# A change to a kernel

A Trainium2 kernel in raw Bass. Each change is traced through the code before it is run; then its result is given, and at the end why.

## The inputs

From the reference program:

~~~python
kernel_name = 'mk_macaron_d1_jaxref_r8_32f7de'
~~~

The reference program's inputs, by name, type and shape:

~~~text
L0_attn_x: float32 [8, 512, 128]
L0_attn_q_w: float32 [128, 128]
L0_attn_q_b: float32 [128]
L0_attn_kv_w: float32 [128, 256]
L0_attn_kv_b: float32 [256]
L0_attn_o_w: float32 [128, 128]
L0_attn_o_b: float32 [128]
L0_ffn_ln_gamma: float32 [128]
L0_ffn_ln_beta: float32 [128]
L0_ffn_abel_w: float32 [128, 128]
L0_ffn_abel_b: float32 [128]
L0_ffn_moe_gate_w: float32 [128, 8]
L0_ffn_moe_gate_b: float32 [8]
L0_ffn_ew1: float32 [8, 128, 256]
L0_ffn_eb1: float32 [8, 256]
L0_ffn_ew2: float32 [8, 256, 128]
L0_ffn_eb2: float32 [8, 128]
L0_ffn_gens: float32 [3, 128, 128]
L0_ffn_gc_w: float32 [256, 1]
L0_ffn_gc_b: float32 [1]
~~~

## The kernel

This version passes the check below. Parts that the changes do not touch are left out, as marked.

~~~python
from contextlib import ExitStack
import numpy as np
import concourse.bass as bass
from concourse import mybir
FP32 = mybir.dt.float32
FP32R = mybir.dt.float32r
BF16 = mybir.dt.bfloat16
U32 = mybir.dt.uint32
ALU = mybir.AluOpType
ACT = mybir.ActivationFunctionType
AX = mybir.AxisListType
P = 128
BATCH, SEQ, D = 8, 512, 128
NT = SEQ // P
CH = BATCH
NH = 16
HD = D // NH
NG = 4
NQ = NH // NG
# ... lines 20 to 26 left out
SQUARINGS = 18
TAYLOR = 11
BLOCK = NQ * HD
ROW_MAX = 3 * BLOCK
ROW_BIAS = ROW_MAX + 2 * NQ
Q_PARTS = (0, 0, 1)
K_PARTS = (0, 1, 0)
HALF = NG // 2
AT_STATS = 3
AT_OUT, AT_NORMALISE = (5, 7, 9, 11), (6, 8, 10, 12)
AT_Y_T, AT_Y, AT_OUT_PROJECT, AT_NORM, AT_ADD = 13, 14, 15, 14, 17
AT_X_T, AT_X_HIGH, AT_X_LOW = 16, 17, 18
# ... lines 39 to 47 stand in the diff
    for q in range(0, NQ, 2):
        yield "full", q
        yield "mixed", q
# ... lines 51 to 60 stand in the diff
    def __init__(self, sem, per):
        self.sem, self.per = sem, per
    def value(self, item, step=None):
        return item * self.per + (self.per if step is None else step)
class Run:
    def __init__(self, engine, steps, item):
        self.engine, self.steps, self.item, self.done = engine, steps, item, 0
    def step(self, instruction):
        instruction.then_inc(self.steps.sem, 1)
        self.done += 1
    def join(self):
        self.engine.wait_ge(self.steps.sem, self.steps.value(self.item, self.done))
    def join_alone(self, passed):
        self.join()
        self.engine.sem_inc(passed, 1)
    def end(self):
        assert self.done == self.steps.per, (self.done, self.steps.per)
def macaron_block(nc, x, q_w, q_b, k_w, k_b, v_w, v_b, o_w, o_b, ln_gamma, ln_beta, abel_w, abel_b,
# ... lines 79 to 81 left out
    with ctx:
        def sb(name, shape, dt=FP32):
            return ctx.enter_context(nc.sbuf_tensor(name, shape, dt))
        def bank(name, shape=(P, 512), dt=FP32):
            return ctx.enter_context(nc.psum_tensor(name, list(shape), dt))
        def sem(name):
            return ctx.enter_context(nc.semaphore(name))
        x_all = sb("x_all", [P, CH * NT, D])
        ident = sb("ident", [P, P])
# ... lines 91 to 132 left out
        arena = sb("arena", [P, 2 * NQ * PT_W])
        taken = [0]
        def piece(*shape):
# ... lines 136 to 138 left out
            assert taken[0] <= 2 * NQ * PT_W
# ... lines 140 to 146 left out
        bias_k = piece(NQ, SEQ)
        bias_q = piece(NG, SEQ)
# ... lines 149 to 159 left out
        moe = [piece(NT, D) for _ in range(2)]
        skip, diff = piece(NT, D), piece(NT, D)
        w_pad = piece(NT, P)
        dot = piece(NT, D)
        taken[0] = 0
        pT = [piece(NQ, PT_W) for _ in range(2)]
        xh, qf, kf, yn = z, xn, work[:, 2 * SEQ:3 * SEQ], z
        yT = xn.rearrange("p (t d) -> p t d", t=NT)
        x_hi, x_lo, qs, ks = parts[:, 0, :], parts[:, 1, :], parts[:, 2:4, :], parts[:, 0:2, :]
        qT = [sb(f"qT{i}", [P, NG, SEQ], FP32R) for i in range(2)]
        kZ = [sb(f"kZ{i}", [P, NH, SEQ], FP32R) for i in range(2)]
# ... lines 171 to 177 stand in the diff
        oT = sb("oT", [P, NG, SEQ])
        qs_first, ks_first = oT[:, 0:2, :].bitcast(FP32R), oT[:, 2:4, :].bitcast(FP32R)
        rden = [sb(f"rden{i}", [P, NG, NQ]) for i in range(2)]
        o_flat = oT[:, :, :].rearrange("p a b -> p (a b)")
        gen_sb, gen_T, pow2, rot, pow3_T = (
            o_flat[:, i * NROT * P:(i + 1) * NROT * P].rearrange("p (r n) -> p r n", r=NROT) for i in range(5))
        poly, poly2 = (
            work[:, i * NROT * P:(i + 1) * NROT * P].rearrange("p (r n) -> p r n", r=NROT) for i in range(2))
        norm, norm_all, shrink_m = (sb(n, [P, NROT]) for n in ("norm", "norm_all", "shrink_m"))
        over = sb("over", [P, NROT, SQUARINGS])
        shrink = sb("shrink", [P, NROT, SQUARINGS])
# ... lines 189 to 194 left out
        ps_a, ps_b, ps_o, ps_m = [banks[0], banks[1], banks[4]], banks[2:4], banks[5], banks[6:8]
# ... lines 196 to 244 left out
        fdf = Steps(sem("fdf"), 1)
        aln = Steps(sem("aln"), 14)
        pwa = Steps(sem("pwa"), 1)
        atr = Steps(sem("atr"), 1)
        ahi = Steps(sem("ahi"), 1)
        asp = Steps(sem("asp"), 1)
        qpj, kpj, vpj = Steps(sem("qpj"), 1), Steps(sem("kpj"), 1), Steps(sem("vpj"), 1)
        qev, kev, qhi, khi = (Steps(sem(n), 1) for n in ("qev", "kev", "qhi", "khi"))
        vnx = Steps(sem("vnx"), 1)
        qks = Steps(sem("qks"), 2)
        vev = Steps(sem("vev"), 1)
# ... lines 256 to 265 stand in the diff
        oev = Steps(sem("oev"), NG)
        otr = Steps(sem("otr"), NT)
        yno = Steps(sem("yno"), 2 * NT)
        ytr = Steps(sem("ytr"), 1)
        yev = Steps(sem("yev"), 1)
        opj = Steps(sem("opj"), 1)
        xob = Steps(sem("xob"), 1)
        xat = Steps(sem("xat"), 1)
        block = ctx.enter_context(nc.Block())
        def wait(engine, steps, item, step=None):
            engine.wait_ge(steps.sem, steps.value(item, step))
# ... lines 277 to 289 left out
        def xs(b, t=None):
            if isinstance(b, int):
                return x_all[:, NT * b:NT * b + NT, :] if t is None else x_all[:, NT * b + t, :]
            if t is None:
# ... lines 294 to 298 left out
        def _(sp):
            sp.dma_start(gen_sb, gens.rearrange("r p n -> p r n")).then_inc(ld_gen, 16)
            sp.dma_start(consts[:, :], consts_c).then_inc(ld_gen, 16)
            sp.dma_start(ident[:, :], ident_c).then_inc(ld_gen, 16)
            for dst, src in ((small_w[:, W_AB:W_AB + D], abel_w), (small_w[:, W_Q:W_Q + D], q_w),
                             (small_w[:, W_K:W_K + D], k_w), (small_w[:, W_V:W_V + D], v_w), (small_w[:, W_G:W_G + E], moe_gate_w),
                             (wo_sb[:, :], o_w), (w1_in, ew1.rearrange("e p h -> p e h")),
                             (w2_in, ew2.rearrange("e (j p) d -> p e j d", p=P))):
                sp.dma_start(dst, src).then_inc(ld_w, 16)
            sp.dma_start(x_all[:, :, :], x.rearrange("b (t p) d -> p (b t) d", p=P)).then_inc(ld_x, 16)
            def operands(b, u, h):
                if early(b, 1):
                    sp.wait_ge(bias_in, 2 * (1 + NQ))
                    sp.wait_ge(cst, 7)
                else:
                    wait(sp, sbq, b - 2, UNITS * HALF * (h + 1))
                wait(sp, qks, b)
                groups = slice(HALF * h, HALF * (h + 1))
                sp.dma_start(qT[u][ROW_MAX:ROW_MAX + 2 * NQ, groups, :].bitcast(FP32),
                             zeros_max.bitcast(FP32).unsqueeze(1)
                             .to_broadcast([2 * NQ, HALF, SEQ])).then_inc(opd[h].sem, 16)
                q_src, k_src = (qs_first, ks_first) if early(b, 0) else (qs, ks)
                rows_h = P // 2 * h
                for r in range(3):
                    sp.dma_start(qT[u][BLOCK * r:BLOCK * (r + 1), groups, :].bitcast(FP32),
                                 q_src[rows_h:rows_h + P // 2, Q_PARTS[r], :].bitcast(FP32)).then_inc(opd[h].sem, 16)
                    for q in range(NQ):
# ... lines 326 to 342 stand in the diff
                    maxima(b + 1, 1 - u)
            over_batches(sp, batch)
            ov = out.rearrange("b (t p) d -> p (b t) d", p=P)
            with sp.Fori(0, CH) as c:
                wait(sp, fzb, CH + c)
                sp.dma_start(ov[:, bass.ds(NT * c, NT), :], x_all[:, bass.ds(NT * c, NT), :]).then_inc(stored, 16)
            sp.wait_ge(stored, 16 * CH)
        @block.gpsimd
        def _(pool):
            nc.gpsimd.memset(b2_in, 0.0).then_inc(cst, 1)
            nc.gpsimd.memset(mask_qk[:, :, :], 0.0).then_inc(cst, 1)
# ... lines 354 to 375 left out
            for i, (lo, whole, hi) in enumerate(((small_lo[:, :], small_w, small_hi[:, :]),
                                                 (w1_lo[:, :, :], w1_in, w1_hi[:, :, :]))):
                pool.wait_ge(hi_ok, i + 1)
                nc.gpsimd.tensor_tensor(lo, whole, hi.bitcast(FP32), ALU.subtract).then_inc(lo_ok, 1)
            pool.wait_ge(bias_in, 2 * (1 + NQ))
# ... lines 381 to 391 left out
            def ffn(layer):
                def first_norm(g, c, u):
# ... lines 394 to 396 left out
                    nc.gpsimd.tensor_tensor(y[u], xs(c), mv[:, :, 0:1].to_broadcast([P, NT, D]),
                                            ALU.subtract).then_inc(yn1.sem, 1)
                    wait(pool, yn1, g, 1)
                    nc.gpsimd.tensor_tensor(y[u], y[u], rstd[:, 0, :].unsqueeze(2).to_broadcast([P, NT, D]),
                                            ALU.mult).then_inc(yn1.sem, 1)
                def difference(g, u):
# ... lines 403 to 405 left out
                    nc.gpsimd.tensor_tensor(diff, moe[u], ab[u], ALU.subtract).then_inc(fdf.sem, 1)
                def chunk(c, u, first, last):
                    g = CH * layer + c
                    if not first:
# ... lines 410 to 443 left out
            def batch(b, u, first, later):
                if later >= 1:
                    v_place(b + 1, 1 - u)
                if later == 2:
# ... lines 448 to 459 left out
        def _(act):
            def x_high(b):
# ... lines 462 to 464 left out
                elif early(b, 1):
                    wait(act, vpj, b - 1)
                else:
                    for half in opd:
                        wait(act, half, b - 1)
                nc.scalar.activation(x_hi, ps_m[0][:, :], ACT.Copy).then_inc(ahi.sem, 1)
            def q_k(b):
# ... lines 472 to 474 left out
                elif early(b, 2):
# ... lines 476 to 478 left out
                nc.scalar.activation(qf, ps_m[1][:, :], ACT.Identity, bias=cols[:, C_QBS:C_QBS + 1],
# ... lines 480 to 483 left out
                nc.scalar.activation(kf, ps_m[0][:, :], ACT.Identity,
                                     bias=cols[:, C_KB:C_KB + 1]).then_inc(kev.sem, 1)
            def v_k_high(b):
# ... lines 487 to 489 left out
                nc.scalar.activation(v_next[:, :], ps_m[1][:, :], ACT.Copy).then_inc(vnx.sem, 1)
                wait(act, asp, b)
                wait(act, kev, b)
                dst = ks_first if early(b, 0) else ks
                nc.scalar.activation(dst[:, 0, :], kf, ACT.Copy).then_inc(khi.sem, 1)
            def q_high(b):
# ... lines 496 to 499 left out
                nc.scalar.activation(dst[:, 0, :], qf, ACT.Copy).then_inc(qhi.sem, 1)
# ... lines 501 to 510 left out
            for u in range(2):
                nc.scalar.activation(qT[u][:, :, :], bias_q, ACT.Copy).then_inc(bias_in, 1)
                for g in range(NQ):
                    nc.scalar.activation(kZ[u][:, NG * g:NG * g + NG, :], bias_k[:, g:g + 1, :].to_broadcast([P, NG, SEQ]),
                                         ACT.Copy).then_inc(bias_in, 1)
            act.wait_ge(ld_w, LOADS_W * 16)
            nc.scalar.activation(small_hi[:, :], small_w, ACT.Copy).then_inc(hi_ok, 1)
            nc.scalar.activation(w1_hi[:, :, :], w1_in, ACT.Copy).then_inc(hi_ok, 1)
            act.wait_ge(bias_in, 2 * (1 + NQ))
            for q in range(4):
                act.wait_ge(w2T_pe, q + 1)
                nc.scalar.activation(w2_T[:, 2 * q:2 * q + 2, :, :],
                                     banks[4 + q][:, :].rearrange("p (e j d) -> p e j d", e=2, j=NJ),
                                     ACT.Copy).then_inc(w2T_ok, 1)
            act.wait_ge(w2T_pe, 5)
            nc.scalar.activation(b2_T, banks[3][:, 0:P], ACT.Copy).then_inc(w2T_ok, 1)
# ... lines 527 to 538 left out
            def ffn(layer):
# ... lines 540 to 548 left out
                def w_rows(g):
# ... lines 550 to 552 left out
                    nc.scalar.activation(wT[:, :], ps_w[:, :], ACT.Copy).then_inc(wtc.sem, 1)
                def moe_start(g, u):
# ... lines 555 to 557 left out
                    nc.scalar.activation(moe[u], ps_w[:, :].rearrange("p (t d) -> p t d", t=NT),
                                         ACT.Copy).then_inc(moe0.sem, 1)
# ... lines 560 to 571 left out
                def chunk(c, u, first, last):
# ... lines 573 to 580 left out
                    if not first:
# ... lines 582 to 585 left out
                    elif layer == 0:
# ... lines 587 to 603 left out
            def attention():
                def exp_(b, n):
                    t, i = divmod(n, UNITS)
                    kind, q = list(units())[i]
                    wait(act, sbq, b, n + 1)
                    if i == 0 and not (early(b, 0) and t < 2):
                        act.wait_ge(pv.sem, pv.value(b, t - 1))
                    if kind == "full":
                        dst, src = pT[t % 2][:, q, 0:512], score_bank(b, n)[0][:, :]
                    elif kind == "mixed":
                        dst, src = pT[t % 2][:, q, 512:1024], score_bank(b, n)[0][:, :]
                    else:
# ... lines 616 to 626 stand in the diff
                        wait(act, otr, b - 1)
                    else:
                        for half in opd:
                            wait(act, half, 0)
                    nc.scalar.activation(oT[:, t, :], ps_o[:, :], ACT.Copy).then_inc(oev.sem, 1)
                def y_evac(b):
                    wait(act, ytr, b)
                    if isinstance(b, int) and b == BATCH - 1:
                        wait(act, split, CH)
                    elif isinstance(b, int) and b == BATCH - 2:
                        wait(act, qks, BATCH - 1)
                    else:
                        wait(act, qks, b + 2)
                    nc.scalar.activation(yT, ps_m[0][:, :].rearrange("p (t d) -> p t d", t=NT),
                                         ACT.Copy).then_inc(yev.sem, 1)
                def batch(b, u, first, later):
                    for n in range(N_UNITS):
                        exp_(b, n)
                        if n == 2 and not first:
                            o_evac(b - 1, 3)
                        if n == AT_Y and not first:
                            y_evac(b - 1)
                        if later == 2:
                            if n == AT_X_HIGH:
                                x_high(b + 2)
                            if n == AT_QK:
                                q_k(b + 2)
                                q_high(b + 2)
                            if n == AT_V:
# ... lines 656 to 661 stand in the diff
                            xn_(CH)
                x_high(1)
# ... lines 664 to 670 stand in the diff
            ffn(0)
            attention()
            nc.scalar.activation(cols[:, C_TMP:C_TMP + 1], cols[:, C_BETA:C_BETA + 1],
                                 ACT.Gelu).then_inc(gelu_table, 1)
            ffn(1)
        @block.vector
        def _(dve):
            v = nc.vector
            s = Run(dve, set_dve, 0)
            def hand(semaphore):
                s.join()
# ... lines 682 to 685 left out
            s.step(v.tensor_copy(ident_bf[:, :], ident[:, :]))
# ... lines 687 to 692 left out
            s.join()
            s.step(v.tensor_tensor(shrink[:, :, :], over[:, :, :],
                                   consts[:, SQUARINGS:2 * SQUARINGS].unsqueeze(1)
                                   .to_broadcast([P, NROT, SQUARINGS]), ALU.mult))
            s.join()
            s.step(v.tensor_scalar(shrink[:, :, :], shrink[:, :, :], 1.0, None, ALU.add))
            s.join()
            s.step(v.tensor_reduce(shrink_m[:, :], shrink[:, :, :], AX.X, ALU.min))
            s.join()
            for r in range(NROT):
                s.step(v.tensor_scalar(gen_sb[:, r, :], gen_sb[:, r, :], shrink_m[:, r:r + 1], None, ALU.mult))
# ... lines 704 to 707 left out
            identity = ident[:, :].unsqueeze(1).to_broadcast([P, NROT, P])
# ... lines 709 to 719 left out
            def series(dst, k):
                s.step(v.tensor_scalar(poly, gen_sb, fact[k + 1], None, ALU.mult))
                s.join()
                s.step(v.scalar_tensor_tensor(poly, pow2, fact[k + 2], poly, ALU.mult, ALU.add))
                s.join()
                s.step(v.scalar_tensor_tensor(dst, identity, fact[k], poly, ALU.mult, ALU.add))
                s.join()
# ... lines 727 to 737 left out
            s.step(v.tensor_scalar(cols[:, C_QBS:C_QBS + 1], cols[:, C_QB:C_QB + 1], SCALE, None, ALU.mult))
            s.step(v.tensor_scalar(cols[:, C_GCBH:C_GCBH + 1], cols[:, C_GCB:C_GCB + 1], 0.5, None, ALU.mult))
# ... lines 740 to 746 left out
            def fold_rotation():
# ... lines 748 to 753 left out
                s.join()
# ... lines 755 to 759 left out
                s.join()
                s.step(v.scalar_tensor_tensor(b2_rot[:, :], b2_hi[:, :].bitcast(FP32),
                                              consts[:, 2 * SQUARINGS:2 * SQUARINGS + 1], b2_f, ALU.mult, ALU.add))
                dve.wait_ge(lo_ok, 2)
                s.join()
                dve.sem_inc(w_ready, 1)
            def statistics(run, src):
                for t in range(NT):
                    run.step(v.bn_stats(stat[:, t, :], src(t)))
# ... lines 769 to 771 left out
                run.join()
                run.step(v.tensor_scalar(var[:, 0, :], mv[:, :, 1], EPS, None, ALU.add))
                run.step(v.tensor_scalar(var[:, 1, :], mv[:, :, 1], 1.0 + EPS, EPS * EPS, ALU.mult, ALU.add))
            def normalise_tiles(run, src, rs, dst):
                for t in range(NT):
                    run.step(v.tensor_scalar(dst(t), src(t), mv[:, t, 0:1], rs[:, t:t + 1],
                                             ALU.subtract, ALU.mult))
# ... lines 779 to 782 left out
            def attention_norm(b):
                run = Run(dve, aln, b)
                run.done = 10
                if early(b, 0):
                    wait(dve, tr, CH - 1)
                elif early(b, 2):
# ... lines 789 to 793 left out
                run.end()
            def x_low(b):
                wait(dve, ahi, b)
                v.tensor_tensor(x_lo, ps_m[0][:, :], x_hi.bitcast(FP32), ALU.subtract).then_inc(asp.sem, 1)
            def q_k_low(b):
                q_, k_ = (qs_first, ks_first) if early(b, 0) else (qs, ks)
                wait(dve, qhi, b)
                v.tensor_tensor(q_[:, 1, :], qf, q_[:, 0, :].bitcast(FP32), ALU.subtract).then_inc(qks.sem, 1)
                wait(dve, khi, b)
                v.tensor_tensor(k_[:, 1, :], kf, k_[:, 0, :].bitcast(FP32), ALU.subtract).then_inc(qks.sem, 1)
# ... lines 804 to 808 left out
            def norms(g, c):
                run = Run(dve, ln, g)
                run.done = 10
# ... lines 812 to 814 left out
                elif not early(g, 0):
                    wait(dve, tr, g - 1)
                normalise_tiles(run, lambda t: xs(c, t), rstd[:, 1, :], lambda t: z[:, t, :])
                run.end()
            def split_(g, u):
                run = Run(dve, split, g)
                wait(dve, xnf, g)
                if isinstance(g, int) and g == CH:
                    for half in opd:
                        wait(dve, half, BATCH - 1)
                elif not early(g, 1):
                    wait(dve, up, g - 2)
                run.step(v.tensor_copy(xn_hi[u], xn))
                run.join()
                run.step(v.tensor_tensor(xn_lo[u], xn, xn_hi[u].bitcast(FP32), ALU.subtract))
                run.end()
            def top_two(g):
# ... lines 832 to 843 left out
                run.step(v.tensor_tensor(gap[:, :], top[:, :, 0], top[:, :, 1], ALU.subtract))
# ... lines 845 to 851 left out
            def ffn(layer):
                def expert_weights(g, u):
                    run = Run(dve, route, g)
                    run.done = 10
                    run.join()
                    run.step(v.tensor_copy(top_f[:, :, :], top_i[:, :, 0:2]))
                    run.join()
# ... lines 859 to 862 left out
                    run.step(v.tensor_scalar(w12[:, :, 0], th[:, :], 0.5, 0.5, ALU.mult, ALU.add))
                    run.step(v.tensor_scalar(w12[:, :, 1], th[:, :], -0.5, 0.5, ALU.mult, ALU.add))
                    run.join()
                    for k in range(2):
                        run.step(v.tensor_tensor(pick[:, k, :, :], pick[:, k, :, :],
                                                 w12[:, :, k:k + 1].to_broadcast([P, NT, E]), ALU.mult))
                    run.join()
                    run.step(v.tensor_tensor(w_exp[u][:, :, :], pick[:, 0, :, :], pick[:, 1, :, :], ALU.add))
                    run.join()
                    run.step(v.tensor_copy(w_hi[:, :, :], w_exp[u][:, :, :]))
                    run.join()
# ... lines 874 to 878 left out
                    run.step(v.tensor_tensor(w_pad[:, :, E:2 * E], w_exp[u][:, :, :],
                                             w_hi[:, :, :].bitcast(FP32), ALU.subtract))
                    run.step(v.tensor_copy(w_pad[:, :, 2 * E:3 * E], w_hi[:, :, :].bitcast(FP32)))
                    run.end()
                def accumulate(g, u, e):
# ... lines 884 to 888 left out
                    for t in range(NT):
                        v.scalar_tensor_tensor(moe[u][:, t, :], ps_dn[e % 2][:, t * D:(t + 1) * D],
                                               w_exp[u][:, t, e:e + 1], moe[u][:, t, :],
                                               ALU.mult, ALU.add).then_inc(acc.sem, 1)
                def gate_dots(g, src, row, ins, outs, step):
                    run = Run(dve, fza, g)
                    run.done = step
                    if step:
                        wait(dve, acc, g)
                        run.join()
# ... lines 899 to 902 left out
                    for t in range(NT):
                        run.step(v.tensor_tensor_reduce(out=dot[:, t, :], in0=src[:, t, :], in1=rows[:, row:row + D],
                                                        scale=1.0, scalar=ins(t), op0=ALU.mult, op1=ALU.add,
# ... lines 906 to 910 left out
                def finish_skip(g, c):
                    run = Run(dve, fzb, g)
                    wait(dve, fsk, g)
                    run.step(v.scalar_tensor_tensor(xs(c), skip, 0.5, xs(c), ALU.mult, ALU.add))
                def finish_gate(g, c):
                    run = Run(dve, fzb, g)
                    run.done = 1
                    wait(dve, fth, g)
                    run.step(v.tensor_scalar(gate[:, :], thg[:, :], 0.25, 0.25, ALU.mult, ALU.add))
                    wait(dve, fdf, g)
                    run.join()
                    for t in range(NT):
                        run.step(v.scalar_tensor_tensor(xs(c, t), diff[:, t, :], gate[:, t:t + 1], xs(c, t),
                                                        ALU.mult, ALU.add))
                    run.end()
                def chunk(c, u, first, last):
# ... lines 927 to 929 left out
                    elif layer == 0:
# ... lines 931 to 934 left out
                    elif layer == 0:
# ... lines 936 to 939 left out
                    if not first:
                        finish_skip(g - 1, c - 1)
                    accumulate(g, u, 2)
                    if not first:
# ... lines 944 to 971 left out
                    keep_squares(range(12, 15))
                g0 = CH * layer
                expert_weights(g0, 0)
                if layer == 0:
                    keep_squares(range(15, SQUARINGS))
                    fold_rotation()
                over_chunks(dve, chunk)
                finish_skip(g0 + CH - 1, CH - 1)
                finish_gate(g0 + CH - 1, CH - 1)
            def attention():
                def reduce_(b, n):
# ... lines 983 to 990 stand in the diff
                    elif kind == "mixed":
                        v.tensor_reduce(mx[:, 2, q, t:t + 1], src[:, 0:384], AX.X, ALU.max)
                        v.tensor_reduce(mx[:, 0, q, t:t + 1], src[:, 384:512], AX.X, ALU.max).then_inc(red.sem, 1)
# ... lines 994 to 1011 stand in the diff
                    wait(dve, otr, b, i + 1)
                    src = ps_m[i % 2][:, :].rearrange("p (t q c) -> p t q c", t=NG, q=NQ)
                    if i == 0 and isinstance(b, int) and b == BATCH - 1:
                        wait(dve, tr, CH)
                    elif i == 0 and not early(b, 0):
                        wait(dve, ytr, b - 1)
                    run.step(v.reciprocal(rden[i % 2][:, :, :], src[:, :, :, HD]))
                    run.join()
                    run.step(v.tensor_tensor(yn[:, i, :].rearrange("p (q t c) -> p t q c", t=NG, q=NQ),
                                             src[:, :, :, 0:HD],
                                             rden[i % 2][:, :, :].unsqueeze(3).to_broadcast([P, NG, NQ, HD]), ALU.mult))
                def add_out(b):
                    wait(dve, opj, b)
                    wait(dve, xob, b)
                    v.tensor_tensor(xs(b), ps_m[1][:, :].rearrange("p (t d) -> p t d", t=NT), xs(b),
                                    ALU.add).then_inc(xat.sem, 1)
                def batch(b, u, first, later):
                    for n in range(N_UNITS):
                        if not first:
                            if n in AT_NORMALISE:
                                normalise(b - 1, AT_NORMALISE.index(n))
                            if n == AT_ADD:
                                add_out(b - 1)
                        if later == 2:
                            if n == AT_STATS:
                                attention_stats(b + 2)
                            if n == AT_NORM:
                                attention_norm(b + 2)
                            if n == AT_X_LOW:
# ... lines 1041 to 1049 stand in the diff
                            if n == AT_NORM:
                                norms(CH, 0)
                            if n == AT_X_LOW:
                                split_(CH, 0)
                            if n == AT_QK_PROJECT + 1:
# ... lines 1055 to 1070 stand in the diff
                add_out(BATCH - 1)
            ffn(0)
            wait(dve, fzb, CH - 1)
            attention()
            wait(dve, xat, BATCH - 1)
            ffn(1)
        @block.tensor
        def _(pe):
            mm = nc.tensor.matmul
            def split_product(outp, a_hi, a_lo, b_hi, b_lo):
                mm(outp, a_hi, b_hi, start=True, stop=False)
                mm(outp, a_hi, b_lo, start=False, stop=False)
# ... lines 1083 to 1087 left out
            def each_transposed(bank_, src):
                for r in range(NROT):
                    last = nc.tensor.transpose(banks[bank_][:, r * P:(r + 1) * P], src[:, r, :], ident[:, :])
# ... lines 1091 to 1104 left out
            def transpose_w2(q):
                for i in range(4):
                    e, j = 2 * q + i // 2, i % 2
                    last = nc.tensor.transpose(banks[4 + q][:, i * P:(i + 1) * P], w2_in[:, e, j, :], ident[:, :])
                last.then_inc(w2T_pe, 1)
            def transpose_b2():
                pe.wait_ge(ld_pool, 4 * 16)
                nc.tensor.transpose(banks[3][:, 0:P], b2_in, ident[:, :]).then_inc(w2T_pe, 1)
# ... lines 1113 to 1135 left out
            def transpose_x(b):
# ... lines 1137 to 1140 left out
                elif early(b, 1):
                    wait(pe, khi, b - 1)
                elif early(b, 2):
                    wait(pe, mev, b - 2)
                else:
                    wait(pe, yev, b - 3)
                for t in range(NT):
                    last = nc.tensor.transpose(tile(ps_m[0], t), xh[:, t, :], ident[:, :])
                last.then_inc(atr.sem, 1)
            def project_q_k(b):
# ... lines 1151 to 1153 left out
                elif not early(b, 0):
                    wait(pe, vnx, b - 1)
                split_product(ps_m[1][:, :], small_hi[:, W_Q:W_Q + D], small_lo[:, W_Q:W_Q + D],
                              x_hi, x_lo).then_inc(qpj.sem, 1)
                split_product(ps_m[0][:, :], small_hi[:, W_K:W_K + D], small_lo[:, W_K:W_K + D],
                              x_hi, x_lo).then_inc(kpj.sem, 1)
            def project_v(b):
                wait(pe, qev, b)
                for t in range(NT):
                    last = split_product(tile(ps_m[1], t), tile(x_hi, t), tile(x_lo, t),
# ... lines 1164 to 1167 left out
            def transpose_z(g):
                wait(pe, ln, g)
                if at_turn(g):
                    wait(pe, red, BATCH - 1)
                elif not early(g, 0):
                    wait(pe, xnf, g - 1)
                for t in range(NT):
                    last = nc.tensor.transpose(tile(ps_T, t), z[:, t, :], ident[:, :])
                last.then_inc(tr.sem, 1)
            def abel_logits(g, u):
# ... lines 1178 to 1181 left out
                elif not early(g, 0):
# ... lines 1183 to 1188 left out
            def ffn(layer):
                def transpose_w(g):
# ... lines 1191 to 1193 left out
                    elif not early(g, 0):
                        wait(pe, moe0, g - 1)
                    for t in range(NT):
                        last = nc.tensor.transpose(tile(ps_w, t), w_pad[:, t, :], ident[:, :])
# ... lines 1198 to 1213 left out
                def down(g, e):
# ... lines 1215 to 1217 left out
                    elif not (early(g, 0) and e < 2):
# ... lines 1219 to 1224 left out
                def chunk(c, u, first, last):
# ... lines 1226 to 1239 left out
                    elif layer == 0:
# ... lines 1241 to 1269 left out
            def attention():
# ... lines 1271 to 1280 left out
                def scores_for_max(b, u, n):
                    t, i = divmod(n, UNITS)
                    kind, q = list(units())[i]
                    bank_ = ps_a[n % NA]
                    if n % (N_UNITS // 2) == 0:
                        wait(pe, opd[n // (N_UNITS // 2)], b)
                    if n >= NA:
                        wait(pe, red, b, n - NA + 1)
                    elif not early(b, 0):
                        wait(pe, red, b - 1)
                    else:
                        wait(pe, gel, CH - 1)
                        wait(pe, xnf, CH - 1)
                    head = NG * q + t
                    def rows_keys(outp, query_tile, h, keys, start):
                        mm(outp, qT[u][:, t, query_tile * P:(query_tile + 1) * P], kZ[u][:, h, 0:keys],
                           start=start, stop=False, skip_group_check=(kind != "full"))
                    if kind == "full":
                        rows_keys(bank_[:, :], 3, head, 4 * P, True)
                    elif kind == "mixed":
                        rows_keys(bank_[:, 0:3 * P], 2, head, 3 * P, True)
                        rows_keys(bank_[:, 3 * P:4 * P], 0, head, P, False)
                    else:
# ... lines 1304 to 1309 stand in the diff
                        wait(pe, yev, b - 2)
                    else:
# ... lines 1312 to 1324 stand in the diff
                    elif ring == 2:
                        pe.wait_ge(ex.sem, ex.value(b, n - 1))
                    elif n < 2:
                        wait(pe, ex, b - 1)
                    elif n < ring:
                        wait(pe, red, b)
                    else:
                        wait(pe, ex, b, n - ring + 1)
                    head = NG * q + t
                    def keys_rows(outp, block_, h, start):
                        lo = block_ * P
                        mm(outp, kZ[u][:, h, lo:lo + P], qT[u][:, t, lo:SEQ], start=start, stop=False,
# ... lines 1337 to 1339 left out
                    elif kind == "mixed":
                        keys_rows(bank_[:, 0:P], 3, head, True)
                        keys_rows(bank_[:, P:4 * P], 1, head, False)
                    else:
                        keys_rows(bank_[:, 0:2 * P], 2, head, True)
                        keys_rows(bank_[:, 2 * P:4 * P], 2, head + NG, False)
                    masks(bank_, kind, mask_kq, (0, 0, 0)).then_inc(sbq.sem, 1)
                def values(b, u, t, kb):
# ... lines 1348 to 1354 left out
                    for q in range(NQ):
                        n = SEQ - kb * P
                        last = mm(ps_o[32 * q:32 * q + HD + 1, kb * P:SEQ],
                                  vA[u][:, kb, NG * q + t, :], pT[t % 2][:, q, PT_KB[kb]:PT_KB[kb] + n],
# ... lines 1359 to 1361 left out
                def transpose_o(b, i):
                    if i == 0:
# ... lines 1364 to 1367 left out
                        else:
                            wait(pe, mev, b + 1)
                    elif i == 1:
                        if isinstance(b, int) and b == BATCH - 2:
                            wait(pe, xat, b - 1)
                        elif isinstance(b, int) and b == BATCH - 1:
# ... lines 1374 to 1378 left out
                    for t in range(NG):
                        ins = nc.tensor.transpose(tile(ps_m[i % 2], t), oT[:, t, i * P:(i + 1) * P], ident[:, :])
                    ins.then_inc(otr.sem, 1)
                def transpose_y(b):
                    wait(pe, yno, b)
                    for t in range(NT):
                        ins = nc.tensor.transpose(tile(ps_m[0], t), yn[:, t, :], ident[:, :])
                    ins.then_inc(ytr.sem, 1)
                def project_o(b):
                    wait(pe, yev, b)
                    for t in range(NT):
# ... lines 1390 to 1406 stand in the diff
                                values(b - 1, 1 - u, NG - 1, NT // 2 + n)
                            if n in AT_OUT:
                                transpose_o(b - 1, AT_OUT.index(n))
                            if n == AT_Y_T:
                                transpose_y(b - 1)
                            if n == AT_OUT_PROJECT:
                                project_o(b - 1)
                        if t and i in AT_VALUES:
                            values(b, u, t - 1, AT_VALUES.index(i))
                        if later == 2:
                            if n == AT_X_T:
                                transpose_x(b + 2)
                            if n == AT_QK_PROJECT:
                                project_q_k(b + 2)
                            if n == AT_V_PROJECT:
                                project_v(b + 2)
                        if later >= 1 and n == AT_MAX_T:
                            transpose_max(b + 1)
                        if later == 0:
                            if n == AT_X_T:
# ... lines 1427 to 1433 stand in the diff
                        project_q_k(1)
# ... lines 1435 to 1441 stand in the diff
                for i in range(NT):
                    transpose_o(BATCH - 1, i)
                transpose_y(BATCH - 1)
                project_o(BATCH - 1)
            ffn(0)
            attention()
            ffn(1)
_FFN = ["ln_gamma", "ln_beta", "abel_w", "abel_b", "moe_gate_w", "moe_gate_b", "ew1", "eb1", "ew2", "eb2",
        "gens", "gc_w", "gc_b"]
def by_group(a):
    parts = a.reshape(a.shape[:-1] + (NQ, NG // HALF, HALF, HD))
# ... lines 1453 to 1463 left out
def constants():
    f = np.float32
    i = np.arange(SEQ)
    bias_q = np.zeros((P, NG, SEQ), f)
    bias_k = np.zeros((P, NQ, SEQ), f)
    for q in range(NQ):
        row = ROW_BIAS + 3 * q
        for t in range(NG):
            slope = (NG * q + t + 1) / NH
# ... lines 1473 to 1477 left out
        bias_k[ROW_MAX + 2 * q:ROW_MAX + 2 * (q + 1), q] = 1.0
# ... lines 1479 to 1482 left out
    return {"ident": np.eye(P, dtype=f), "bias_q": bias_q, "bias_k": bias_k, "powers": powers}
# ... lines 1484 to 1496 left out
~~~

## The check

Each version is built for the chip and then run in the instruction-level simulator with its race detector on. The run must end, and the outputs must be finite and agree with the reference within bounds. A version can fail by a data race, a semaphore race, a deadlock, NaN or inf, wrong values, a read of memory that it has not written, or a refusal by the build. The simulator fills memory that was never written with NaN and refuses most reads of bytes that still belong to an earlier tile. The race detector takes semaphore waits and drains, with what follows from them, as order. Queue order serves between TensorE's matmuls and transposes, except in the row-tile case below; on another engine it does not order a compute instruction's write after an earlier compute instruction's read, whatever the distance. It also counts as data races, when nothing orders them, two engines on one PSUM bank and 32-partition quadrant, reads included; two matmuls from different row tiles of one tiling mode into one bank and quadrant; and two Pool instructions in which different Q7 cores both read or both write the same 16 partitions, the cores being counted from each operand's start partition. A wait on an engine's compute instruction covers its earlier compute instructions. Most reads of SBUF or PSUM bytes last written under another tensor's name are refused, padding included.

## Change 1, to the kernel above

~~~diff
--- before.py
+++ after.py
@@ -39,9 +39,10 @@
 AT_QK_PROJECT, AT_QK, AT_V_PROJECT, AT_V, AT_LOW = 20, 21, 22, 23, 24
 AT_VALUES = (1, 3, 5, 7)
 AT_MAX_T, AT_MAX = 35, 36
+AT_FIRST_MAX, AT_FIRST_MAX_T, AT_FIRST_MAX_COPY = 13, 14, 15
 UNITS = 10
 N_UNITS = UNITS * NG
-A_SLOTS, A_FIRST = 34, 0
+A_SLOTS = 34
 PT_KB = (0, 640, 1024, 512)
 PT_W = 1280
 def units():
@@ -51,10 +52,11 @@
         yield "full", q + 1
         yield "mixed", q + 1
         yield "pair", q
-def beside(slot):
-    def until(n):
-        return min(N_UNITS, A_FIRST + (N_UNITS - A_FIRST) * n // A_SLOTS)
-    return range(until(slot) if slot else 0, until(slot + 1))
+def beside(slot, b, first):
+    ahead = [(b, n) for n in range(N_UNITS // 2, N_UNITS)] if first else []
+    ahead += [(b + 1, n) for n in range(N_UNITS)]
+    until = [min(len(ahead), len(ahead) * n // A_SLOTS) for n in (slot, slot + 1)]
+    return ahead[until[0]:until[1]]
 def early(item, last):
     return isinstance(item, int) and item <= last
 class Steps:
@@ -171,7 +173,7 @@
         vA = [sb(f"vA{i}", [P, NT, NH, HD + 1]) for i in range(2)]
         mx = sb("mx", [P, NT, NQ, NG])
         mx_h = sb("mx_h", [P, NT, NQ, NG], FP32R)
-        mx2 = sb("mx2", [P, NT, NQ, 2, NG])
+        mx2 = sb("mx2", [P, NT, NG // HALF, NQ, 2, HALF])
         mT_zero = sb("mT_zero", [32 + 2 * NQ, SEQ], FP32R)
         mT, zeros_max = mT_zero[0:32, :], mT_zero[32:32 + 2 * NQ, :]
         v_next = sb("v_next", [P, SEQ])
@@ -256,10 +258,10 @@
         opd = [Steps(sem(f"opd{h}"), 16 * (3 + 3 * NQ + 1)) for h in range(2)]
         sa = Steps(sem("sa"), N_UNITS)
         red = Steps(sem("red"), N_UNITS)
-        mxs = Steps(sem("mxs"), 3)
-        mtr = Steps(sem("mtr"), 1)
-        mev = Steps(sem("mev"), 1)
-        mdm = Steps(sem("mdm"), 16)
+        mxs = Steps(sem("mxs"), 8)
+        mtr = Steps(sem("mtr"), 2)
+        mev = Steps(sem("mev"), 2)
+        mdm = Steps(sem("mdm"), 32)
         sbq = Steps(sem("sbq"), N_UNITS)
         ex = Steps(sem("ex"), N_UNITS)
         pv = Steps(sem("pv"), NG)
@@ -326,17 +328,25 @@
                         row, src = BLOCK * r + HD * q, rows_h + HD * HALF * q
                         sp.dma_start(kZ[u][row:row + HD, NG * q + HALF * h:NG * q + HALF * (h + 1), :].bitcast(FP32),
                                      k_src[src:src + HD * HALF, K_PARTS[r], :].bitcast(FP32)).then_inc(opd[h].sem, 16)
+            def maximum_rows(u, h, src):
+                sp.dma_start(qT[u][ROW_MAX:ROW_MAX + 2 * NQ, HALF * h:HALF * (h + 1), :].bitcast(FP32),
+                             src.bitcast(FP32)).then_inc(mdm.sem, 16)
+            def first_maxima(h):
+                wait(sp, mev, 0, h + 1)
+                maximum_rows(0, h, mT[0:16, :])
             def maxima(b, u):
                 wait(sp, mev, b)
-                sp.dma_start(qT[u][ROW_MAX:ROW_MAX + 2 * NQ, :, :].bitcast(FP32),
-                             mT.bitcast(FP32)).then_inc(mdm.sem, 16)
+                for h in range(NG // HALF):
+                    maximum_rows(u, h, mT[16 * h:16 * (h + 1), :])
             operands(0, 0, 0)
             operands(0, 0, 1)
+            first_maxima(0)
             operands(1, 1, 0)
-            maxima(0, 0)
             def batch(b, u, first, later):
                 if later >= 1:
                     operands(b + 1, 1 - u, 1)
+                if first:
+                    first_maxima(1)
                 if later == 2:
                     operands(b + 2, u, 0)
                 if later >= 1:
@@ -616,11 +626,15 @@
                         dst = pT[t % 2][:, q:q + 2, 1024:PT_W]
                         src = score_bank(b, n)[0][:, :].rearrange("p (h n) -> p h n", h=2)
                     nc.scalar.activation(dst, src, ACT.Exp).then_inc(ex.sem, 1)
+                def first_maxima(h):
+                    wait(act, mtr, 0, h + 1)
+                    if h:
+                        wait(act, mdm, 0, 16)
+                    nc.scalar.activation(mT[0:16, :], ps_m[0][0:16, :], ACT.Copy).then_inc(mev.sem, 1)
                 def maxima(b):
                     wait(act, mtr, b)
-                    if not early(b, 0):
-                        wait(act, mdm, b - 1)
-                    nc.scalar.activation(mT, ps_m[0][0:32, :], ACT.Copy).then_inc(mev.sem, 1)
+                    wait(act, mdm, b - 1)
+                    nc.scalar.activation(mT, ps_m[0][0:32, :], ACT.Copy).then_inc(mev.sem, 2)
                 def o_evac(b, t):
                     act.wait_ge(pv.sem, pv.value(b, t + 1))
                     if not early(b, 0):
@@ -656,6 +670,8 @@
                                 v_k_high(b + 2)
                         if n % UNITS == AT_VALUES[-1] + 1 and n > UNITS:
                             o_evac(b, n // UNITS - 1)
+                        if n == AT_FIRST_MAX_COPY and first:
+                            first_maxima(1)
                         if n == AT_MAX and later >= 1:
                             maxima(b + 1)
                         if n == AT_X_HIGH and later == 0:
@@ -664,7 +680,7 @@
                 q_k(1)
                 q_high(1)
                 v_k_high(1)
-                maxima(0)
+                first_maxima(0)
                 over_batches(act, batch)
                 o_evac(BATCH - 1, 3)
                 y_evac(BATCH - 1)
@@ -983,8 +999,8 @@
                     t, i = divmod(n, UNITS)
                     kind, q = list(units())[i]
                     wait(dve, sa, b, n + 1)
-                    if n == 0 and not early(b, 0):
-                        wait(dve, mxs, b - 1)
+                    if n % (N_UNITS // 2) == 0 and not early(b, 0):
+                        wait(dve, mxs, b - 1, 4 * (n // (N_UNITS // 2) + 1))
                     src = ps_a[n % NA]
                     if kind == "full":
                         v.tensor_reduce(mx[:, 3, q, t:t + 1], src[:, :], AX.X, ALU.max).then_inc(red.sem, 1)
@@ -994,18 +1010,20 @@
                     else:
                         v.tensor_reduce(mx[:, 1, q:q + 2, t], src[:, :].rearrange("p (h n) -> p h n", h=2),
                                         AX.X, ALU.max).then_inc(red.sem, 1)
-                def maxima(b):
+                def maxima(b, h):
                     run = Run(dve, mxs, b)
-                    wait(dve, red, b)
-                    run.step(v.tensor_scalar(mx_h[:, :, :, :], mx[:, :, :, :], -1.0, None, ALU.mult))
-                    run.join()
+                    run.done = 4 * h
+                    wait(dve, red, b, N_UNITS // 2 * (h + 1))
+                    groups = slice(HALF * h, HALF * (h + 1))
+                    m, mh = mx[:, :, :, groups], mx_h[:, :, :, groups]
                     if not early(b, 0):
                         wait(dve, mtr, b - 1)
-                    mh = mx_h[:, :, :, :].bitcast(FP32)
-                    run.step(v.tensor_copy(mx2[:, :, :, 0, :], mh))
-                    run.step(v.scalar_tensor_tensor(mx2[:, :, :, 1, :], mx[:, :, :, :], -1.0, mh,
-                                                    ALU.mult, ALU.subtract))
-                    run.end()
+                    run.step(v.tensor_scalar(m, m, -1.0, None, ALU.mult))
+                    run.join()
+                    run.step(v.tensor_copy(mh, m))
+                    run.join()
+                    run.step(v.tensor_copy(mx2[:, :, h, :, 0, :], mh.bitcast(FP32)))
+                    run.step(v.tensor_tensor(mx2[:, :, h, :, 1, :], m, mh.bitcast(FP32), ALU.subtract))
                 def normalise(b, i):
                     run = Run(dve, yno, b)
                     run.done = 2 * i
@@ -1041,9 +1059,11 @@
                                 x_low(b + 2)
                             if n == AT_LOW:
                                 q_k_low(b + 2)
+                        if first and n == AT_FIRST_MAX:
+                            maxima(0, 1)
                         if later >= 1:
-                            for a in beside(n):
-                                reduce_(b + 1, a)
+                            for item, a in beside(n, b, first):
+                                reduce_(item, a)
                         if later == 0:
                             if n == AT_STATS:
                                 stats_(CH, 0)
@@ -1055,16 +1075,17 @@
                                 abel_bias(CH)
                                 top_two(CH)
                     if later >= 1:
-                        maxima(b + 1)
+                        for h in range(NG // HALF):
+                            maxima(b + 1, h)
                 attention_stats(1)
                 attention_norm(1)
-                for n in range(N_UNITS):
+                for n in range(N_UNITS // 2):
                     if n == 5:
                         x_low(1)
                     if n == 12:
                         q_k_low(1)
                     reduce_(0, n)
-                maxima(0)
+                maxima(0, 0)
                 over_batches(dve, batch)
                 for i in range(NT):
                     normalise(BATCH - 1, i)
@@ -1304,6 +1325,17 @@
                         rows_keys(bank_[:, 0:2 * P], 1, head, 2 * P, True)
                         rows_keys(bank_[:, 2 * P:4 * P], 1, head + NG, 2 * P, False)
                     masks(bank_, kind, mask_qk, (3 * P, 2 * P, P)).then_inc(sa.sem, 1)
+                def first_transpose_max(h):
+                    wait(pe, mxs, 0, 4 * (h + 1))
+                    if h:
+                        wait(pe, mev, 0, 1)
+                    else:
+                        wait(pe, kev, 1)
+                    for i in range(NT):
+                        last = nc.tensor.transpose(ps_m[0][0:16, i * P:(i + 1) * P],
+                                                   mx2[:, i, h, :, :, :].rearrange("p q a t -> p (q a t)"),
+                                                   ident[:, :])
+                    last.then_inc(mtr.sem, 1)
                 def transpose_max(b):
                     wait(pe, mxs, b)
                     if isinstance(b, int) and b == BATCH - 1:
@@ -1312,13 +1344,16 @@
                         wait(pe, kev, b + 1)
                     for i in range(NT):
                         last = nc.tensor.transpose(ps_m[0][0:32, i * P:(i + 1) * P],
-                                                   mx2[:, i, :, :, :].rearrange("p g a t -> p (g a t)"), ident[:, :])
-                    last.then_inc(mtr.sem, 1)
+                                                   mx2[:, i, :, :, :, :].rearrange("p h q a t -> p (h q a t)"),
+                                                   ident[:, :])
+                    last.then_inc(mtr.sem, 2)
                 def scores(b, u, n):
                     t, i = divmod(n, UNITS)
                     kind, q = list(units())[i]
                     bank_, ring = score_bank(b, n)
-                    if n == 0:
+                    if early(b, 0) and n % (N_UNITS // 2) == 0:
+                        wait(pe, mdm, b, 16 * (n // (N_UNITS // 2) + 1))
+                    elif n == 0:
                         wait(pe, mdm, b)
                     if early(b, 0) and n < ring:
                         wait(pe, acc, CH - 1)
@@ -1390,17 +1425,16 @@
                         ins = mm(tile(ps_m[1], t), yT[:, t, :], wo_sb[:, :], start=True, stop=True)
                     ins.then_inc(opj.sem, 1)
                 def batch(b, u, first, later):
-                    if later >= 1:
-                        for a in beside(0):
-                            scores_for_max(b + 1, 1 - u, a)
                     if not first:
                         for kb in range(NT // 2):
                             values(b - 1, 1 - u, NG - 1, kb)
                     for n in range(N_UNITS):
                         t, i = divmod(n, UNITS)
-                        if later >= 1 and n:
-                            for a in beside(n):
-                                scores_for_max(b + 1, 1 - u, a)
+                        if later >= 1:
+                            for item, a in beside(n, b, first):
+                                scores_for_max(item, u if item is b else 1 - u, a)
+                        if first and n == AT_FIRST_MAX_T:
+                            first_transpose_max(1)
                         scores(b, u, n)
                         if not first:
                             if n < NT // 2:
@@ -1427,7 +1461,7 @@
                                 transpose_z(CH)
                             if n == AT_QK_PROJECT:
                                 abel_logits(CH, 0)
-                for n in range(N_UNITS):
+                for n in range(N_UNITS // 2):
                     if n == 3:
                         transpose_x(1)
                     if n == 8:
@@ -1435,7 +1469,7 @@
                     if n == 10:
                         project_v(1)
                     scores_for_max(0, 0, n)
-                transpose_max(0)
+                first_transpose_max(0)
                 over_batches(pe, batch)
                 for kb in range(NT):
                     values(BATCH - 1, 1, 3, kb)
~~~

### Trace

**Step 1. The diff in order.**
- Constants: three slots 13, 14 and 15 are added. `A_FIRST` goes. `beside` now lists (batch, unit) pairs.
- `mx2` becomes [P, 4, 2, 4, 2, 2], the same 128 words per partition.
- `mxs` goes to 8, `mtr` 2, `mev` 2, `mdm` 32 per item.
- SP: `first_maxima(h)` is added, `maxima` becomes two DMAs, and `operands(1, 1, 0)` now follows `first_maxima(0)`.
- ACT: `first_maxima(h)` copies `ps_m[0][0:16]` to `mT[0:16]`. `maxima` always waits on `mdm`, and adds 2 to `mev`.
- DVE: `reduce_` waits on half of `mxs`; `maxima(b, h)` negates `mx` in place; the prelude runs 20 units.
- PE: `first_transpose_max(h)`, half waits in `scores`, the `beside(0)` work moves after two `values` calls, and the prelude runs 20 units.

**Step 2. Constants corrected.** The line reads `AT_FIRST_MAX, AT_FIRST_MAX_T, AT_FIRST_MAX_COPY = 13, 14, 15`, so DVE works at 13, PE at 14, ACT at 15.

**Step 3. `beside`.** In the first batch there are 20 + 40 = 60 pairs over 34 slots. Slot 0 gives [0:1], which is (0,20). Slot 11 gives [19:21], which is (0,39) and (1,0). Slot 12 gives [21:22], slot 33 ends at 60, and later slots are empty. Other batches have 40 pairs, as before. `u if item is b else 1 - u`: with b = 0 the first 20 items are the very object b, and b + 1 never is. So buffers 0 and 1 are picked rightly. A register b makes more `b + 1` expressions than before; how those are built is not shown.

**Step 4. Score ring for maxima.** `ps_a` has three banks, so does (1,0) overwrite a bank still being read? `wait(pe, red, b - 1)` asks for red ≥ 40, so all reductions of batch 0 are over. (0,20) has n ≥ NA and asks for `red` 18, continuing the prelude's chain. At n = 20 PE also takes `wait(pe, opd[1], 0)`, the operands of groups 2 and 3. Ordered.

**Step 5. `mx` reuse.** DVE runs (1,0) at slot 11 and (1,1) at slot 12, before `maxima(0, 1)` at 13. Do they spoil it? Units 0 to 19 have t = 0 or 1, and write groups 0:2; `maxima(0, 1)` touches 2:4. (1,0) waits `mxs` ≥ 4, after every read by `maxima(0, 0)`. (1,20) is pair 40, slot 22, and waits `mxs` ≥ 8. For b ≥ 1 the values are 8(b−1)+4 and 8(b−1)+8, both reached after the previous batch. No clash.

**Step 6. Inside `maxima`.** The first step follows `red` at 20(h+1), so all reductions for its groups have completed. Four steps each, `done` starting at 4h: joins at 8b+4h+1 and +2. Negate, join, round into `mx_h`, join, then copy and subtract. `mx_h` of the previous batch was last read at step 8b, which the join at 8b+1 covers. The overwrite of `mx2` follows `wait(dve, mtr, b - 1)`, 2b, both transposes. For b = 0, h = 1 the wait is absent, but half 1 of `mx2` has had no reader. The values are −max, its rounding and the remainder, as formerly.

**Step 7. Operand shapes.** The output `mx2[:, :, h, :, 1, :]` has free strides 32, 4, 1 and counts 4, 4, 2: three free dims that do not merge. The unchanged `normalise` gives `tensor_tensor` an output with strides 8, 32, 1, also three, so that form is within what the instruction takes. Both inputs start at partition 0 and the in-place negate has identical input and output elements, so a two-port split does not cross itself.

**Step 8. Row order.** `mT` row 16h + 4q + 2a + t goes to destination [8 rows, 2 groups, 512], that is row 2q + a, group 2h + t. `bias_k` has ones at `ROW_MAX + 2 * q` for two rows, so this matches. The steady transpose flattens h q a t to 32 rows, and each DMA takes its 16. The source starting at partition 16 is a DMA's, not an engine's.

**Step 9. `ps_m[0]`.** `first_transpose_max(0)` waits `kev` for batch 1, the last evacuation of that bank in the prelude. ACT copies, `mev` = 1. At slot 14 PE waits `mev` ≥ 1 and `mxs` ≥ 8. ACT at 15 waits `mtr` ≥ 2, copies, `mev` = 2. `transpose_x(2)` at 16 waits `wait(pe, mev, b - 2)`, value 2. So PE never meets a live ACT read there. `transpose_max(1)` and ACT's copy of 32 rows move `mtr` and `mev` to 4, which later waits `value(1)` ask for.

**Step 10. `mT` and `qT`.** ACT's second copy waits `mdm` ≥ 16, the first DMA's full count. The second DMA is issued only after `mev` = 2, so its increments cannot meet the wait for 16. For b ≥ 1 the two DMAs share `mdm`, but every wait asks for the total 32(b+1); the Trainium skill's DMA page warns of shared counts, and only the complete sum is used here. The second DMA overwrites the zero rows of groups 2:4 after `mev` ← `mtr` ← `mxs` ← `red` 40 ← `sa` 40, so all maximum matmuls have read them. `scores(0, 0)` waits 16, `scores(0, 20)` waits 32. `operands(2, ...)` overwrites groups only after `sbq` 20 or 40.

**Step 11. Deadlock?** SP holds `operands(1, 1, 0)` behind `mev` 1, which needs ACT's batch-1 projections, 20 units and `qks` from DVE; none needs operands of batch 1. In batch 0 SP sends `operands(1, 1, 1)` before it blocks on `mev` 2. PE needs opd[0] of item 1 at slot 11 and opd[1] at slot 22: both sent. PE at 14 needs DVE at 13, which needs `sa` up to slot 12. ACT at 15 needs `scores(0, 15)`, issued after the transpose. PE at 16 needs ACT at 15. DVE at 18 waits for x_high at ACT 17. At PE slot 20 `mdm` 32 needs SP, freed by ACT at 15. The order runs forward throughout. Moving `beside(0)` after `values` adds only waits on ACT's earlier exponentials and copies.

**Step 12. Compute increments of 2.** `then_inc(mtr.sem, 2)` and `then_inc(mev.sem, 2)` are new. The Trainium skill's constraint list says compute semaphores increment by 1. It does not say that a builder refuses 2, and the printed lines show no such check. This remains an open risk, not a finding.

**Step 13. Weighing.** No ordering, value or shape fault follows from the printed lines. The riskiest new access is the second write of `mT[0:16]` and of the `qT` maximum rows, closed by `wait(act, mdm, 0, 16)` and `wait(sp, mev, 0, h + 1)`. The remaining doubt is the increment of 2 and left-out waits. The forecast is that the version passes.

Verdict before the run: it passes the check (chance of passing: 82 in 100).

### Result

The version failed with a semaphore race.

~~~text
SemaphoreRace: SP (I-126) increments semaphore 170:opd1 from 256 to 272 and is not ordered after PE (I-6976)'s wait for it >= 256, which can be met by SP (I-86) (incremented it to 16), SP (I-87) (incremented it to 32), SP (I-88) (incremented it to 48), SP (I-89) (incremented it to 64), SP (I-90) (incremented it to 80), SP (I-91) (incremented it to 96), SP (I-92) (incremented it to 112), SP (I-93) (incremented it to 128), SP (I-94) (incremented it to 144), SP (I-95) (incremented it to 160), SP (I-96) (incremented it to 176), SP (I-97) (incremented it to 192), SP (I-98) (incremented it to 208), SP (I-99) (incremented it to 224), SP (I-100) (incremented it to 240), SP (I-101) (incremented it to 256) and also by SP (I-87) (incremented it to 32), SP (I-88) (incremented it to 48), SP (I-89) (incremented it to 64), SP (I-90) (incremented it to 80), SP (I-91) (incremented it to 96), SP (I-92) (i
~~~

## Trying a fix

SP's I-126 takes `opd1` from 256 to 272, so it is the first DMA of `operands(1, 1, 1)`. PE's I-6976 waits for 256, item 0's full 16 * 16; the message is cut after I-92. The change moved that wait, at n = 20 of `scores_for_max(0, ...)`, from the prelude to slot 0. SP now passes `first_maxima(0)` on `mev` 1, which follows only units 0 to 19 and `opd[0]`. Nothing puts item 1's increments after PE's wait or after item 0's increments. A repair can supply one of these. Item 0's last count can be awaited on SP itself, keeping the early send; moving `first_maxima(1)` forward would hold the operands until ACT's slot 15. `opd[0]` is ordered through `mev` 1, later items through `sbq`.

~~~diff
--- before.py
+++ after.py
@@ -344,4 +344,6 @@
             operands(1, 1, 0)
             def batch(b, u, first, later):
+                if first:
+                    wait(sp, opd[1], b)
                 if later >= 1:
                     operands(b + 1, 1 - u, 1)
~~~

SP issues item 1's second half only after `opd1` reaches 256, so each new increment follows all those that the waits of PE and ACT for 256 count. The awaited DMAs are already issued and need nothing from batch 0, so no cycle arises. No count or space changes. A fault hidden behind this one, in a left-out wait or the increments of 2, remains possible, but the printed `mxs`, `mtr`, `mev` and `mdm` chains hold. Chance of passing: 86 in 100.

The patched version passed the check.

The run confirms that the semaphore race is gone and no other fault shows in the simulator; the patched version was not run on a chip. `wait(sp, opd[1], b)` cures the fault: SP itself now awaits item 0's full count. It gives up only the overlap of item 1's second-half DMAs with item 0's unfinished ones on `opd[1]`. The change stands otherwise, and no other printed place needs mending.

## Why change 1 failed

For a wait for at least a count, an uncounted increment is safe when it is ordered after the wait or after the increments that the wait counted. This is how the check's race detector judges.

In the original kernel `maxima(0, 0)` stood before `operands(1, 1, 1)` and waited for `mev` after all 40 units, so PE had already passed its wait on `opd[1]`.

The Trainium skill's DMA page says that with two DMAs in flight on one semaphore, later completions can fill the count before the earlier data has landed. A chip could thus read stale `qT` or `kZ` rows (not run).

The trace in hindsight. Steps 4 and 11 each held half of the fault. Step 4 noted that unit 20 takes `wait(pe, opd[1], 0)` and closed with "Ordered". Step 11 listed `operands(1, 1, 1)` as sent before SP blocks, and used that only against deadlock. Freedom from deadlock does not show that increments of two items stay apart.

Step 10 asked the right question of `mdm` but never of `opd`. Asking there which PE instruction last precedes SP's item 1 DMAs gives the transposes of `first_transpose_max(0)`, right after unit 19, while unit 20 comes later. Step 13 is therefore false where it says that no ordering fault follows from the printed lines, and it did not count `opd[1]` among the risks.

A smaller slip: (1,20) is pair 40, and slot 22 covers pairs 38 and 39, so it falls in slot 23, not 22 as steps 5 and 11 say. Their conclusions on `mxs` and deadlock do not change. The increments of 2 doubted in step 12 remain in the patched version, which passed the check.

To carry over. When a change moves a wait on a counting DMA semaphore later, or loosens the gate before the next item's DMAs on that semaphore, check that those DMAs are still ordered after that wait, or after the increments that it counts, for instance by a wait for the earlier full count on the issuing engine.
